# A change to a kernel

A Trainium2 kernel in raw Bass. Each change is traced through the code before it is run; then its result is given, and at the end why.

## The inputs

The reference program's inputs, by name, type and shape:

~~~text
x: float32 [128, 128, 256]
ctx_1024: float32 [128, 128, 256]
L0_xattn_wq_w: float32 [256, 256]
L0_xattn_wq_b: float32 [256]
L0_xattn_wk_w: float32 [256, 256]
L0_xattn_wk_b: float32 [256]
L0_xattn_wv_w: float32 [256, 256]
L0_xattn_wv_b: float32 [256]
L0_xattn_wo_w: float32 [256, 256]
L0_xattn_wo_b: float32 [256]
L0_ffn_gate_w: float32 [256, 16]
L0_ffn_gate_b: float32 [16]
L0_ffn_shared_wg: float32 [256, 128]
L0_ffn_shared_wu: float32 [256, 128]
L0_ffn_shared_wd: float32 [128, 256]
L0_ffn_experts_wg: float32 [16, 256, 128]
L0_ffn_experts_wu: float32 [16, 256, 128]
L0_ffn_experts_wd: float32 [16, 128, 256]
~~~

## The kernel

This version passes the check below. Parts that the changes do not touch are left out, as marked.

~~~python
import concourse.bass as bass
from concourse import mybir
import math
from contextlib import ExitStack
fp32 = mybir.dt.float32
fp16 = mybir.dt.float16
bf16 = mybir.dt.bfloat16
u32 = mybir.dt.uint32
i32 = mybir.dt.int32
ALU = mybir.AluOpType
ACT = mybir.ActivationFunctionType
AX = mybir.AxisListType
P = 128
# ... lines 14 to 17 left out
class Batch:
    def __init__(self, turn, offset, batches, unroll=2):
        self.turn, self.offset, self.batches, self.unroll = turn, offset, batches, unroll
        self.number = turn * unroll + offset
        self.slot = offset % 2
        self.slot4 = offset % 4
        self.slot8 = offset % 8
    def before(self, n):
        return Batch(self.turn, self.offset - n, self.batches, self.unroll)
    def exists(self):
        return not isinstance(self.number, int) or 0 <= self.number < self.batches
def after(engine, signal, batch, each=1, nth=None):
    if batch.exists():
        nth = each if nth is None else nth
        engine.wait_ge(signal, batch.turn * (batch.unroll * each) + batch.offset * each + nth)
def landed(engine, signals, batch, each=16):
# ... lines 34 to 37 left out
def after_up_to(engine, signal, batch, each=1):
# ... lines 39 to 42 left out
def quad_of(batch):
    return Batch(batch.turn, batch.offset // 4, batch.batches // 4, batch.unroll // 4)
# ... lines 45 to 48 left out
def of_pair(pair, j):
    return Batch(pair.turn, 2 * pair.offset + j, 2 * pair.batches, 2 * pair.unroll)
# ... lines 51 to 55 left out
def xattn_moe_kernel(nc, x, ctx_t, wq_t, wq_b, wk_t, wk_b, wv_t, wv_b, wo_t, wo_b,
                     gate_w, gate_b, shared_gu, shared_d, experts_gu, experts_d, out):
    TOKENS, D = x.shape
    BATCHES = TOKENS // P
    E = gate_w.shape[1]
    I = shared_d.shape[0]
    DC = D // P
    HC = 4
    PARTS = 2
    SPLIT = 96
    FIRST = (0, SPLIT)
    COUNT = (SPLIT, BATCHES - SPLIT)
# ... lines 68 to 75 left out
    assert all(n % TURN == 0 for n in PART_TILES) and SPLIT % 4 == 0
# ... lines 77 to 83 left out
    QUAD = 4 * P
    LEAD = 8
    SLOTS = H // 2
    PAIRS = BATCHES // 2
    DRAIN = BATCHES + LEAD
# ... lines 89 to 95 stand in the diff
        for i in range(DRAIN + EARLY // 2):
            step(Batch(0, i, BATCHES, 8))
            if i >= DRAIN:
                for n in range(2 * (i - DRAIN), 2 * (i - DRAIN) + 2):
                    tile_step(Batch(0, n, TILES, TURN))
    def for_experts_and_last(tile_step, last_step):
        taken = 0
        for n in range(EARLY, TILES + LAG + 1):
            tile_step(Batch(0, n, TILES, TURN))
            due = max(0, n + 1 - LAST0) * (SPLIT // 2 - HELD) // (TILES + LAG + 1 - LAST0)
            for q in range(taken, due):
                last_step(Batch(0, q, PAIRS, 4))
            taken = due
        for q in range(taken, PAIRS + 4):
            last_step(Batch(0, q, PAIRS, 4))
# ... lines 111 to 113 left out
    halves_dram = nc.dram_tensor("halves", [2, 4, 3, P, QUAD], fp16).ap()
    with ExitStack() as stack:
        def sb(name, shape, dt=fp32):
            return stack.enter_context(nc.sbuf_tensor(name, shape, dt))
        def pb(name, shape, dt=fp32):
            return stack.enter_context(nc.psum_tensor(name, shape, dt))
        def sem(name):
            return stack.enter_context(nc.semaphore(name))
        wq_sb = sb("wq_sb", [P, DC, D])
        wk_sb = sb("wk_sb", [P, DC, D])
        wv_sb = sb("wv_sb", [P, DC, D])
        wo_sb = sb("wo_sb", [P, DC, D])
        router_sb = sb("router_sb", [P, DC, E])
        gu_sb = sb("gu_sb", [P, DC, 2 * I])
        sd_sb = sb("sd_sb", [P, D])
        eg_sb = sb("eg_sb", [P, E, DC, 2 * I])
        ed_sb = sb("ed_sb", [P, E, D])
        qk_bias = sb("qk_bias", [P, 4])
        wo_b_row = sb("wo_b_row", [1, D])
        gate_b_row = sb("gate_b_row", [1, E])
        bv_col = sb("bv_col", [P, DC])
        bv_rep = sb("bv_rep", [P, DC, P])
# ... lines 136 to 144 left out
        ident = sb("ident", [P, P])
        ident_bf = sb("ident_bf", [P, P], bf16)
        earlier = sb("earlier", [P, P], bf16)
        pick = sb("pick", [P, HC, P], bf16)
        minus_half = sb("minus_half", [P, 1])
        region_start = sb("region_start", [P, PARTS, E])
        slot_all = sb("slot_all", [P, BATCHES, TOP_K])
        expert_all = sb("expert_all", [P, BATCHES, TOP_K])
        kept = sb("kept", [P, BATCHES, 5])
        gate_all = kept[:, :, 0:TOP_K]
# ... lines 155 to 160 stand in the diff
        x_res = [sb(f"x_res{n}", [P, D]) for n in range(8)]
        xn = two("xn", [P, D])
        c_t = two("c_t", [P, DC, QUAD])
        xn_t = two("xn_t", [P, DC, QUAD])
        qk_hi = [sb(f"qk_hi{n}", [P, QUAD], fp16) for n in range(4)]
        qk_lo = [sb(f"qk_lo{n}", [P, QUAD], fp16) for n in range(4)]
        q_room, k_room = two("q_room", [P, SLOTS * QUAD // 2]), two("k_room", [P, SLOTS * QUAD // 2])
        q_t = [room[:].bitcast(fp16).rearrange("p (j t) -> p j t", j=SLOTS) for room in q_room]
        k_t = [room[:].bitcast(fp16).rearrange("p (j t) -> p j t", j=SLOTS) for room in k_room]
# ... lines 170 to 181 left out
        o_t = two("o_t", [P, DC, P])
        x1 = two("x1", [P, D])
        xn2 = [sb(f"xn2_{n}", [P, WIDE]) for n in range(4)]
        xn2_t = two("xn2_t", [P, DC, P])
# ... lines 186 to 210 left out
        gate_sum = sb("gate_sum", [P, BATCHES])
        def carved(room, first, n, shape=(P, D)):
            width = math.prod(shape[1:])
            tiles = [room[:, first + k * width:first + (k + 1) * width] for k in range(n)]
            return tiles if len(shape) == 2 else [a.rearrange("p (c t) -> p c t", c=shape[1]) for a in tiles]
        xe = x_sb
        xe_t = [room[:, :, 2 * P:3 * P] for room in xn_t]
        te, ge = ([room[:, n, 3 * P:3 * P + I] for room in xn_t] for n in range(2))
        he_t = carved(k_room[0], 0, 2, (P, I))
        now_gu = carved(probs[0][:].rearrange("p r c t -> p (r c t)"), 0, 4, (P, DC, 2 * I))
        now_d = carved(v_room, 10 * D, 6)
        ye = carved(probs[1][:].rearrange("p r c t -> p (r c t)"), 0, 8)
        tsh, gsh, hsh_t = (carved(v_room, 4 * n * I, 2, (P, 2 * I)) for n in range(3))
        pair = (P, 2, D)
        y_back = [two_rows for room in q_room for two_rows in carved(room, 0, 2, (P, 2, TOP_K * D))]
        xn3, part = carved(k_room[1], 0, 2, pair), carved(k_room[1], 4 * D, 2, pair)
        total = carved(v_room, 12 * I, 2, pair)
        x1_back = [half for room in c_t for half in carved(room[:].rearrange("p c t -> p (c t)"), 0, 2, pair)]
        xn3_t = [room[:, :, 0:2 * P] for room in xn_t]
# ... lines 230 to 236 stand in the diff
        ps_wo = b6[:, 0:D]
        ps_ot = b6[:, D:2 * D].rearrange("p (c t) -> p c t", c=DC)
        ps_xn = b7[:, 0:D].rearrange("p (c t) -> p c t", c=DC)
        ps_x2 = b7[:, D:2 * D].rearrange("p (c t) -> p c t", c=DC)
        ps_rank = b7[:, 0:E]
        ps_router = b7[:, E:2 * E]
        ps_mt = ps_s[:, 3, :].bitcast(bf16)[:, 0:P]
# ... lines 244 to 252 stand in the diff
        ps_repeated = [b4[:, 0:TC[0] * P], b7[:, 3 * P:3 * P + TC[1] * P]]
        wk_in, wq_in, wv_in, w_in, w_in2 = (sem(n) for n in ("wk_in", "wq_in", "wv_in", "w_in", "w_in2"))
        consts, setup_v, setup_p, setup_pe, setup_done = (
            sem(n) for n in ("consts", "setup_v", "setup_p", "setup_pe", "setup_done"))
# ... lines 257 to 260 left out
        halves_out = [sem(f"halves_out{n}") for n in range(4)]
# ... lines 262 to 264 left out
        names = """stats1_done mv1_done ve1_done rstd1_done xn_done x_res_done
            xn_turned xnt_kept proj_made hi_done lo_done v_made v_done
# ... lines 267 to 274 left out
            centred_done xn3_done both_done xn3_turned xn3_kept gsh_made tsh_done gsh_done hsh_done
            shared_made part_done part2_done
            total_done""".split()
        S = {n: sem(n) for n in names}
# ... lines 279 to 283 left out
        block = stack.enter_context(nc.Block())
# ... lines 285 to 293 left out
            return list(values)
        @block.sync
        def _(sp):
# ... lines 297 to 302 stand in the diff
                             ).then_inc(c_in[q.slot], 16)
# ... lines 304 to 328 stand in the diff
                                 ).then_inc(qk_in[kind][q.slot], 16)
            def fill(n, first, last):
                for e in range(first, last):
                    sp.dma_start(xs_dram[n][e * REGION[n]:e * REGION[n] + P, :], zeros[:]).then_inc(zeroed, 16)
            def load_expert(e):
                if e == 0:
                    sp.dma_start(gu_sb[:], chunked(shared_gu)).then_inc(w_in2, 16)
                    sp.dma_start(sd_sb[:], shared_d).then_inc(w_in2, 16)
                sp.dma_start(eg_sb[:, e], chunked(experts_gu[e])).then_inc(w_in2, 16)
# ... lines 338 to 347 stand in the diff
                if 0 <= i.number - 7 < FILLS:
                    sp.wait_ge(consts, 3)
                    fill(0, E * (i.number - 7) // FILLS, E * (i.number - 6) // FILLS)
                if i.number >= 32 and i.number % 4 == 0 and (i.number - 32) // 4 < E:
                    fill(1, (i.number - 32) // 4, (i.number - 32) // 4 + 1)
                    load_expert((i.number - 32) // 4)
# ... lines 354 to 361 stand in the diff
                    for n in range(len(xe)):
                        load_tile(Batch(0, n, TILES, TURN))
            first_rows = []
# ... lines 365 to 378 left out
            def tile_step(i):
# ... lines 380 to 382 left out
                if i.number == LAST0 - 8:
                    for n in range(2):
                        sp.wait_ge(x1_out[n], BATCHES // 2 * 16)
                    for n in range(2):
                        load_x1(Batch(0, n, PAIRS, 4))
            def load_y(q):
# ... lines 389 to 393 left out
                sp.dma_start(y_back[q.slot4],
                             ys_dram[bass.ds(q.number * (4 * P), 4 * P), :].rearrange("(j p k) d -> p j (k d)", j=2, k=TOP_K)
                             ).then_inc(y_in[q.slot4], 16)
            def load_x1(q):
                after(sp, S["both_done"], q.before(4))
                sp.dma_start(x1_back[q.slot4], pair_rows(x1_dram, q)).then_inc(x1_in[q.slot4], 16)
            def last_step(i):
# ... lines 401 to 405 left out
                if o.exists():
                    after(sp, S["total_done"], o)
                    sp.dma_start(pair_rows(out, o), total[o.slot]).then_inc(total_out[o.slot], 16)
# ... lines 409 to 413 left out
        def _(pool):
# ... lines 415 to 418 left out
            g.memset(minus_half[:], -0.5).then_inc(consts, 1)
# ... lines 420 to 431 left out
            m.then_inc(consts, 1)
            pool.wait_ge(consts, 2)
            def stand(b, k):
                after(pool, stood[k], b.before(1))
                g.tensor_tensor(spare_pool[k][:], minus_half[:], minus_half[:], ALU.add).then_inc(stood[k], 1)
# ... lines 437 to 447 left out
            def scatter(b, k):
                g.indirect_dma_start(
                    xs_dram[part_of(b)][:, :], bass.IndirectOffsetOnAxis(ap=slot_int[b.slot4][:, k:k + 1], axis=0),
                    xn2[b.slot4][:], None).then_inc(sent[k], 16)
# ... lines 452 to 471 left out
            g.memset(ones_e[:], 1.0).then_inc(consts, 1)
            def step(i):
                n, r, w, k, q = i.before(-1), i.before(5), i.before(LEAD + 2), i.before(LEAD + 4), i.before(LEAD + 5)
# ... lines 475 to 479 left out
                if r.exists():
                    if isinstance(i.number, int) and r.number == 0:
# ... lines 482 to 484 left out
                    g.tensor_tensor(x_res[r.slot8][:], x_sb[r.slot8][:, 0:D], attn_bias[:],
                                    ALU.add).then_inc(S["x_res_done"], 1)
                if n.exists():
                    norm_pow(n, ve1, mv1, S["ve1_done"], S["xn_done"], S["rstd1_done"])
# ... lines 489 to 498 left out
            def tile_step(i):
                d = i.before(LAG)
                if d.exists():
                    after(pool, S["dest_done"], four_of(d))
                    after(pool, S["ye_done"], d)
                    g.indirect_dma_start(
                        ys_dram[:, :], bass.IndirectOffsetOnAxis(
                            ap=dest[four_of(d).slot4][:, d.slot4:d.slot4 + 1], axis=0),
# ... lines 507 to 509 left out
            for_attention(step, tile_step)
            for_experts_and_last(tile_step, last_step)
        @block.scalar
        def _(act):
# ... lines 514 to 522 stand in the diff
                    after(act, S["pv_made"], s.before(2))
                    a.activation(probs[s.slot][:, pair:pair + 2, :, :],
                                 ps_s[:, pair:pair + 2, :].rearrange("p r (c t) -> p r c t", c=HC),
                                 ACT.Exp, scale=DH ** -0.5).then_inc(S["probs_done"], 1)
                if w.exists():
                    after(act, S["ot_made"], w)
                    after(act, S["wo_made"], w.before(2))
                    copy(o_t[w.slot][:], ps_ot).then_inc(S["ot_kept"], 1)
                if o.exists():
                    after(act, S["pv_made"], o)
                    after(act, S["o_turned"], o.before(2))
                    copy(o_un[o.slot][:], ps_pv).then_inc(S["pv_kept"], 1)
                if s.exists():
                    after(act, S["max_turned"], s)
                    after(act, S["shifted_made"], s.before(2), 4)
                    copy(max_t[s.slot][:], ps_mt).then_inc(S["max_kept"], 1)
                if p.exists():
# ... lines 540 to 542 left out
                    copy(xn2_t[p.slot][:], ps_x2).then_inc(S["x2_kept"], 1)
                if i.exists():
                    after(act, S["xn_turned"], i)
                    after(act, S["x2_turned"], p)
                    after(act, S["proj_made"], Batch(i.turn, 4 * (i.offset // 4) - 5, BATCHES, i.unroll))
                    copy(xn_t[(i.offset // 4) % 2][:, :, i.slot4 * P:(i.slot4 + 1) * P], ps_xn).then_inc(S["xnt_kept"], 1)
                if s.exists():
                    exps(0)
                if s.exists():
                    exps(2)
                if p.exists():
                    after(act, S["topv_done"], p)
# ... lines 555 to 569 stand in the diff
                    after(act, S["pv_made"], b.before(8))
                    copy(v_sb[b.slot8][:, :, 0:DH], ps_v.rearrange("p (h w) -> p h w", h=H)
                         ).then_inc(S["v_done"], 1)
                if w.exists():
# ... lines 574 to 577 left out
            def tile_step(i):
                t, d = i.before(1), i.before(LAG)
                if d.exists():
                    after(act, S["ye_made"], d)
                    landed(act, ye_out, d.before(8))
                    copy(ye[d.slot8], pe_y).then_inc(S["ye_done"], 1)
                if i.exists():
                    after(act, S["xe_turned"], i)
                    after(act, S["ge_made"], i.before(2))
                    copy(xe_t[i.slot][:], pe_xe[i.slot]).then_inc(S["xe_kept"], 1)
                if t.exists():
                    after(act, S["ge_made"], t)
                    after(act, S["ge_done"], t.before(2))
                    a.activation(te[t.slot][:], pe_gu[t.slot][:, 0:P], ACT.Tanh, scale=0.5
                                 ).then_inc(S["te_done"], 1)
            def last_step(i):
# ... lines 594 to 596 left out
                if i.exists():
                    landed(act, x1_in, i)
                    after(act, S["xn3_turned"], i.before(2))
                    for j in range(2):
                        b = of_pair(i, j)
                        m = a.activation(xn3[i.slot][:, j, :], x1_back[i.slot4][:, j, :], ACT.Identity,
                                         bias=of_batch(b, 2), scale=of_batch(b, 3))
                    m.then_inc(S["xn3_done"], 1)
                    after(act, S["part_done"], i.before(4))
                    for j in range(2):
                        b = of_pair(i, j)
                        m = a.activation(both[b.slot8][:], x1_back[i.slot4][:, j, :], ACT.Identity,
                                         bias=of_batch(b, 2), scale=of_batch(b, 4))
                    m.then_inc(S["both_done"], 1)
# ... lines 611 to 622 stand in the diff
        def _(dve):
            v = nc.vector
            def stand(slot):
                v.memset(spare_dve[slot][:], 0.0)
            dve.wait_ge(consts, 1)
# ... lines 628 to 631 left out
            v.tensor_scalar(ident[:], col_iota[:], row_iota[:, 0:1], None, ALU.is_equal)
# ... lines 633 to 635 left out
            def turn_biases():
                dve.wait_ge(consts, 2)
                dve.wait_ge(w_in, 16 * 5)
                v.tensor_copy(bv_rep[:], bv_col[:, :].unsqueeze(2).to_broadcast([P, DC, P])).then_inc(setup_p, 1)
            def keep_biases():
                dve.wait_ge(setup_pe, 1)
                v.tensor_copy(attn_bias[:], b6[:, 0:D])
                v.tensor_copy(gate_bias[:], b6[:, D:D + E]).then_inc(setup_done, 1)
# ... lines 644 to 652 left out
            def normalise(b, source, target, mv, ready, done):
                after(dve, ready, b)
                v.tensor_scalar(target[b.offset % len(target)][:, 0:D], source[b.offset % len(source)][:, 0:D], mv[b.slot][:, 0:1],
                                mv[b.slot][:, 2:3], ALU.subtract, ALU.mult).then_inc(done, 1)
            def normalise_x(b):
                after(dve, S["xn_turned"], b.before(2))
                normalise(b, x_sb, xn, mv1, S["rstd1_done"], S["xn_done"])
            first_batch = Batch(0, 0, BATCHES)
            landed(dve, x_in, first_batch)
            v.bn_stats(stats1[0][:], x_sb[0][:, 0:D]).then_inc(S["stats1_done"], 1)
            moments(first_batch, stats1, mv1, "stats1_done", "mv1_done", "xn_done")
            with_eps(first_batch, mv1, ve1, "mv1_done", "ve1_done", "rstd1_done")
            dve.wait_ge(setup_v, 2)
            for c in range(HC):
                v.tensor_scalar(pick[:, c, :], row_mod4[:, 0:1].to_broadcast([P, P]), float(c),
# ... lines 668 to 674 stand in the diff
                    after(dve, S["max_lo_done"], s.before(2))
                    v.tensor_reduce(neg_max[s.slot][:, pair:pair + 2, :],
                                    ps_s[:, pair:pair + 2, :].rearrange("p r (c t) -> p r c t", c=HC),
                                    axis=AX.X, op=ALU.max, negate=True).then_inc(S["max_taken"], 1)
# ... lines 679 to 689 left out
                if w.exists():
                    after(dve, S["wo_made"], w)
                    after(dve, S["x_res_done"], w)
# ... lines 693 to 701 left out
                if n.exists():
                    moments(n, stats1, mv1, "stats1_done", "mv1_done", "xn_done")
# ... lines 704 to 753 left out
                if k.exists():
# ... lines 755 to 758 left out
                    v.tensor_copy(slot_int[k.slot4][:], slot_all[:, bass.ds(k.number, 1), :].rearrange("p a b -> p (a b)")
# ... lines 760 to 768 left out
                if p.exists():
# ... lines 770 to 775 left out
                                    expert_all[:, bass.ds(p.number, 1), :].rearrange("p a b -> p (a b)").unsqueeze(2).to_broadcast([P, TOP_K, E]),
                                    ALU.is_equal).then_inc(S["chosen_done"], 1)
                    after(dve, S["chosen_done"], p)
# ... lines 779 to 789 stand in the diff
                if 0 <= 3 * (i.number - BATCHES - 4) <= DIGITS + 3:
                    for n in range(3):
                        turn_step(0, 3 * (i.number - BATCHES - 4) + n)
            def table_step(g, n):
                along = lambda t: t.unsqueeze(2).to_broadcast([P, TC[g], E])
                across = lambda t: t.unsqueeze(1).to_broadcast([P, TC[g], E])
                if n == 0:
                    dve.wait_ge(S["counted"], g + 1)
                    dve.wait_ge(consts, 3)
# ... lines 799 to 802 left out
                elif n == 1:
                    m = v.tensor_scalar_add(count_int[g][:], rows_of[g][:], float(P - 1))
                elif n == 2:
                    m = v.tensor_scalar(tiles_int[g][:], count_int[g][:], P.bit_length() - 1, None, ALU.logical_shift_right)
                elif n == 3:
                    m = v.tensor_copy(tiles[g][:], tiles_int[g][:])
                elif n == 4:
                    m = v.tensor_tensor_scan(tiles_end[g][:], ones_e[:], tiles[g][:], 0.0, ALU.mult, ALU.add)
                elif n == 5:
# ... lines 812 to 814 left out
                elif n == 6:
                    m = v.scalar_tensor_tensor(back[g][:], tiles[g][:], float(P), rows_of[g][:], ALU.mult, ALU.subtract)
                elif n == 7:
# ... lines 818 to 820 left out
                elif n == 8:
                    m = v.tensor_scalar(tile_iota[g][:], tile_iota[g][:], last_tile[g][:, 0:1], None, ALU.min)
                elif n == 9:
                    m = v.tensor_tensor(per_tile[g][:, 0], across(tiles_end[g][:]), along(tile_iota[g][:]), ALU.is_le)
                elif n == 10:
                    v.tensor_tensor(per_tile[g][:, 1], per_tile[g][:, 0], across(tiles[g][:]), ALU.mult)
                    m = v.tensor_tensor(per_tile[g][:, 2], across(final[g][:]), along(tile_iota[g][:]), ALU.is_equal)
                elif n == 11:
# ... lines 829 to 874 left out
            def finish_kept(n):
                if n == 0:
                    dve.wait_ge(S["norm_kept"], BATCHES)
                    v.scalar_tensor_tensor(kept[:, :, 2], kept[:, :, 2], -1.0, kept[:, :, 3], ALU.mult, ALU.mult)
                    v.tensor_scalar_add(kept[:, :, 4], kept[:, :, 3], 1.0).then_inc(S["norm_ready"], 1)
                if n == 1:
                    dve.wait_ge(S["gate_exp"], BATCHES)
# ... lines 882 to 933 left out
            def tile_step(i):
# ... lines 935 to 937 left out
                if i.slot4 == 0 and i.exists():
# ... lines 939 to 941 left out
                if i.slot4 == 0 and i.exists():
                    place_rows(i)
                if t.exists():
                    after(dve, S["te_done"], t)
                    v.scalar_tensor_tensor(ge[t.slot][:], te[t.slot][:], 1.0, pe_gu[t.slot][:, 0:I],
                                           ALU.add, ALU.mult).then_inc(S["ge_done"], 1)
                if i.slot4 == 0 and i.exists():
                    set_rows(i)
                if t.exists():
                    after(dve, S["ge_done"], t)
                    after(dve, S["ye_made"], t.before(2))
                    v.scalar_tensor_tensor(he_t[t.slot][:], ge[t.slot][:], 0.5, pe_gu[t.slot][:, I:2 * I],
# ... lines 954 to 960 left out
            def last_step(i):
                t, d = i.before(1), i.before(2)
                if d.exists():
                    after(dve, S["both_done"], d)
                    after(dve, S["total_done"], d.before(2))
                    landed(dve, y_in, d)
                    for j in range(2):
                        b = of_pair(d, j)
                        m = v.scalar_tensor_tensor(part[d.slot][:, j, :], y_back[d.slot4][:, j, 0:D], of_batch(b, 0), both[b.slot8][:],
                                                   ALU.mult, ALU.add)
                    m.then_inc(S["part_done"], 1)
# ... lines 972 to 978 stand in the diff
                    for j in range(2):
                        b = of_pair(d, j)
                        m = v.scalar_tensor_tensor(part[d.slot][:, j, :], y_back[d.slot4][:, j, D:2 * D], of_batch(b, 1),
                                                   part[d.slot][:, j, :], ALU.mult, ALU.add)
                    m.then_inc(S["part2_done"], 1)
# ... lines 984 to 996 stand in the diff
            for_experts_and_last(tile_step, last_step)
        @block.tensor
        def _(pe):
            t = nc.tensor
            t_ = nc.tensor.transpose
            def mm(dst, left, right, first=True, last=True, shared=False):
                return t.matmul(dst, left, right, start=first, stop=last, skip_group_check=shared)
            pe.wait_ge(setup_v, 2)
            def make_biases():
                pe.wait_ge(w_in, 16 * 5)
                pe.wait_ge(setup_p, 1)
                for c in range(DC):
                    mm(b6[:, 0:D], bv_rep[:, c, :], wo_sb[:, c, :], c == 0, False)
# ... lines 1010 to 1016 stand in the diff
                    q = quad_of(s).slot
                    return q_t[q][g, 2 * c + r // 2, tokens], k_t[q][g, 2 * c + r // 2, tokens]
                def scores(pair):
                    after(pe, S["probs_done"], s.before(1), 2, pair // 2 + 1)
                    for c in range(HC):
                        for r in (pair, pair + 1):
                            q, k = halves(r, c)
# ... lines 1024 to 1029 stand in the diff
                    scores(0)
                    scores(2)
                if w.exists():
                    after(pe, S["o_done"], w)
                    after(pe, S["x1_done"], w.before(1))
                    for c in range(DC):
                        m = t.transpose(ps_ot[:, c, :], o_sb[w.slot][:, c * P:(c + 1) * P], ident[:])
                    m.then_inc(S["ot_made"], 1)
                if o.exists():
                    after(pe, S["probs_done"], o, 2)
                    after_up_to(pe, S["v_done"], i.before(4))
                    for c in range(HC):
                        for r in range(4):
                            g = slice(32 * r, 32 * r + 32)
                            m = mm(ps_pv[g, c, :], v_sb[o.slot8][:, 4 * c + r, :], probs[o.slot][:, r, c, :])
                    m.then_inc(S["pv_made"], 1)
                if w.exists():
                    after(pe, S["ot_kept"], w)
                    for c in range(DC):
                        m = mm(ps_wo, o_t[w.slot][:, c, :], wo_sb[:, c, :], c == 0, c == DC - 1)
# ... lines 1050 to 1054 left out
                if i.exists():
                    after(pe, S["xn_done"], i)
                    for c in range(DC):
                        m = t.transpose(ps_xn[:, c, :], xn[i.slot][:, c * P:(c + 1) * P], ident[:])
                    m.then_inc(S["xn_turned"], 1)
                if p.exists():
                    after(pe, S["xn2_done"], p)
                    for c in range(DC):
                        m = t.transpose(ps_x2[:, c, :], xn2[p.slot4][:, c * P:(c + 1) * P], ident[:])
# ... lines 1064 to 1068 left out
                if o.exists():
                    after(pe, S["pv_kept"], o)
                    for c in range(HC):
                        m = t.transpose(b5[:, c * P:(c + 1) * P], o_un[o.slot][:, c, :], ident[:])
                    m.then_inc(S["o_turned"], 1)
                if s.exists():
                    after(pe, S["max_kept"], s)
                    for c in range(HC):
                        for r in range(4):
                            q, key_rows = halves(r, c)
                            mm(ps_s[:, r, c * P:(c + 1) * P], key_rows, q, c == 0, False, True)
                    for c in range(HC):
                        for r in range(4):
                            g = slice(32 * r, 32 * r + 32)
                            m = mm(ps_s[:, r, c * P:(c + 1) * P], pick[g, c, :], max_t[s.slot][g, :],
# ... lines 1084 to 1086 left out
                if k.exists():
# ... lines 1088 to 1091 left out
                    mm(ps_rank, earlier[:], chosen_bf[k.slot][:], True, False)
                    mm(ps_rank, ones_bf[:], seen[part_of(k)][:], False, True).then_inc(S["rank_made"], 1)
                    if k.number == SPLIT + 1:
                        mm(ps_count, ones_bf[:], seen[0][:]).then_inc(S["counted"], 1)
                if p.exists():
                    after(pe, S["x2_kept"], p)
                    after(pe, S["xnt_kept"], i)
# ... lines 1099 to 1118 stand in the diff
                    make_biases()
                    pe.wait_ge(wv_in, 16)
                if b.exists():
                    after_first(pe, (S["o_done"], o), (S["v_done"], b.before(1)))
                    for c in range(DC):
                        m = mm(ps_v, c_t[quad_of(b).slot][:, c, b.slot4 * P:(b.slot4 + 1) * P], wv_sb[:, c, :],
                               c == 0, c == DC - 1)
                    m.then_inc(S["v_made"], 1)
                if i.number == BATCHES + 3:
                    pe.wait_ge(S["lo_done"], BATCHES)
                    turn_tables(0)
                if i.number == BATCHES + 5:
                    spread_repeated(0)
            def turn_tables(g):
                pe.wait_ge(S["table"], g * TABLE_STEPS + COLUMN_STEPS)
                for c in range(TC[g]):
                    m = mm(ps_rows[g][:, c * P:(c + 1) * P], table_col[g][:, 1, c:c + 1], ident[:])
                m.then_inc(S["tables_turned"], 1)
                spread_table(g, 0, ps_experts[g])
            def spread_table(g, n, table):
                for c in range(TC[g]):
                    m = mm(table[:, c * P:(c + 1) * P], table_col[g][:, n, c:c + 1].to_broadcast([P, P]), ident[:])
# ... lines 1141 to 1145 left out
            def tile_step(i):
                t, d = i.before(1), i.before(LAG)
                if i.number == 0:
                    pe.wait_ge(w_in2, (2 * E + 2) * 16)
                    pe.wait_ge(S["probs_done"], 2 * BATCHES)
                if i.number == EARLY:
                    pe.wait_ge(S["seen_done"], BATCHES)
                    pe.wait_ge(S["rank_done"], BATCHES)
                    pe.wait_ge(S["biased_done"], BATCHES)
                    mm(ps_count, ones_bf[:], seen[1][:]).then_inc(S["counted"], 1)
# ... lines 1156 to 1159 left out
                if d.exists():
                    after(pe, S["he_done"], d)
                    after(pe, S["ye_done"], d.before(1))
                    mm(pe_y, he_t[d.slot][:], now_d[d.number % 6]).then_inc(S["ye_made"], 1)
                if i.exists():
                    landed(pe, xe_in, i)
                    after(pe, S["xe_kept"], i.before(2))
                    for c in range(DC):
                        m = t_(pe_xe[i.slot][:, c, :], xe[i.slot8][:, c * P:(c + 1) * P], ident[:])
                    m.then_inc(S["xe_turned"], 1)
                if t.exists():
# ... lines 1171 to 1173 left out
                    for n in range(2):
                        for c in range(DC):
                            m = mm(pe_gu[t.slot][:, n * P:(n + 1) * P], now_gu[t.slot4][:, c, n * I:(n + 1) * I],
                                   xe_t[t.slot][:, c, :], c == 0, c == DC - 1)
                    m.then_inc(S["ge_made"], 1)
            def last_step(i):
                t, d = i.before(1), i.before(2)
                if i.number == 0:
                    for name in ("lo_done", "o_done", "v_done", "ot_kept", "x1_done"):
                        pe.wait_ge(S[name], BATCHES)
# ... lines 1184 to 1207 stand in the diff
def kernel(**inputs):
    import numpy as np
    import concourse.bacc as bacc
# ... lines 1211 to 1215 left out
    D = x.shape[-1]
# ... lines 1217 to 1219 left out
    arrays = {
# ... lines 1221 to 1223 left out
        "wv_t": turned("L0_xattn_wv_w"), "wv_b": np.ascontiguousarray(a["L0_xattn_wv_b"].reshape(-1, P).T),
# ... lines 1225 to 1233 left out
    operands = [nc.dram_tensor(name, value.shape, fp32, kind="ExternalInput").ap() for name, value in arrays.items()]
    out = nc.dram_tensor("out", (x.shape[0] * x.shape[1], D), fp32, kind="ExternalOutput").ap()
# ... lines 1236 to 1238 left out
~~~

## The check

Each version is built for the chip and then run in the instruction-level simulator with its race detector on. The run must end, and the outputs must be finite and agree with the reference within bounds. A version can fail by a data race, a semaphore race, a deadlock, NaN or inf, wrong values, a read of memory that it has not written, or a refusal by the build. The simulator fills memory that was never written with NaN and refuses most reads of bytes that still belong to an earlier tile.

## Change 1, to the kernel above

~~~diff
--- before.py
+++ after.py
@@ -89,7 +89,12 @@
     EARLY = 10
     LAST0 = PART_TILES[0] + LAG + 3
     HELD = 2
+    TAIL0 = SPLIT // 2 - HELD + 2
     WIDE = D + 2
+    def projections_at(i):
+        if i.number < 6:
+            return [Batch(0, n, BATCHES, 8) for n in {2: (0,), 3: (1, 2, 3)}.get(i.number, ())]
+        return [i.before(2)] if i.before(2).exists() else []
     def part_of(batch):
         return int(batch.number >= SPLIT)
     def for_attention(step, tile_step):
@@ -155,6 +160,7 @@
         seen = [sb(f"seen{n}", [P, E], bf16) for n in range(PARTS)]
         def two(name, shape, dt=fp32):
             return [sb(f"{name}{n}", shape, dt) for n in range(2)]
+        spare_act = sb("spare_act", [P, 1])
         spare_pool, spare_dve = two("spare_pool", [P, 1]), two("spare_dve", [P, 1])
         x_all = sb("x_all", [P, 8, WIDE])
         x_sb = [x_all[:, n, :] for n in range(8)]
@@ -230,7 +236,8 @@
         both = x_res
         ps_s = pb("ps_s", [P, 4, 512])
         b4, b5, b6, b7 = (pb(f"b{n}", [P, 512]) for n in (4, 5, 6, 7))
-        ps_proj = b4[:, :]
+        def ps_proj(job):
+            return ps_s[:, job.slot4, :] if job.number < 4 else b4[:, :]
         ps_pv = b5[:, :].rearrange("p (c t) -> p c t", c=HC)
         ps_o = b5[:, :].rearrange("p (c r w) -> p c r w", c=HC, r=4)
         ps_v = b5[:, 0:D]
@@ -244,9 +251,16 @@
         pe_xe = [ps_s[:, n, 0:D].rearrange("p (c t) -> p c t", c=DC) for n in range(2)]
         pe_gu = [ps_s[:, 2 + n, 0:2 * P] for n in range(2)]
         pe_y = b4[:, 0:D]
-        pe_sh = b5[:, :]
-        pe_gsh = b6[:, :]
-        pe_xn3 = b7[:, :].rearrange("p (c t) -> p c t", c=DC)
+        def paired(q, bank, second):
+            return second if q.number >= TAIL0 and q.number % 2 else bank[:, :]
+        def pe_sh(q):
+            return paired(q, b5, ps_s[:, 0, :])
+        def pe_gsh(q):
+            return paired(q, b6, ps_s[:, 1, :])
+        def pe_xn3(q):
+            return paired(q, b7, ps_s[:, 2, :]).rearrange("p (c t) -> p c t", c=DC)
+        def room_of(q):
+            return q.before(1) if q.number <= TAIL0 else q.before(2)
         ps_count = b7[:, 2 * E:3 * E]
         ps_rows = [b4[0:1, 0:TC[0] * P], b7[0:1, 0:TC[1] * P]]
         ps_experts = [b4[:, 2 * P:2 * P + TC[0] * P], b7[:, 2 * P:2 * P + TC[1] * P]]
@@ -297,6 +311,10 @@
             chunked = lambda w: w.rearrange("(c p) n -> p c n", p=P)
             def load_x(n):
                 sp.dma_start(x_sb[n.slot8][:, 0:D], rows(x, n)).then_inc(x_in[n.slot8], 16)
+            def load_x_when_free(n):
+                after(sp, S["x_res_done"], n.before(8))
+                after(sp, S["xn_done"], n.before(8))
+                load_x(n)
             def load_ctx(q):
                 tokens = bass.ds(q.number * QUAD, QUAD)
                 sp.dma_start(c_t[q.slot][:], ctx_t[:, tokens].rearrange("(c p) t -> p c t", p=P)
@@ -304,25 +322,27 @@
             load_x(Batch(0, 0, BATCHES))
             sp.dma_start(wk_sb[:], chunked(wk_t)).then_inc(wk_in, 16)
             load_ctx(Batch(0, 0, BATCHES // 4))
-            for b in (1, 2):
+            for b in (1, 2, 3):
                 load_x(Batch(0, b, BATCHES))
             sp.dma_start(qk_bias[:, 0:2], wk_b).then_inc(wk_in, 16)
-            sp.dma_start(wv_sb[:], chunked(wv_t)).then_inc(wv_in, 16)
             sp.dma_start(wq_sb[:], chunked(wq_t)).then_inc(wq_in, 16)
             sp.dma_start(qk_bias[:, 2:4], wq_b).then_inc(wq_in, 16)
+            sp.dma_start(wv_sb[:], chunked(wv_t)).then_inc(wv_in, 16)
             for dst, src in ((bv_col[:], wv_b), (wo_sb[:], chunked(wo_t)), (wo_b_row[:], wo_b), (gate_b_row[:], gate_b),
                              (router_sb[:], chunked(gate_w))):
                 sp.dma_start(dst, src).then_inc(w_in, 16)
-            def keep_halves(job):
+            def write_halves(job):
                 kind, q = job.slot4, quad_of(job)
-                room, stacked, group = halves_dram[q.slot, kind], (k_t, q_t)[kind // 2][q.slot], 64 * (kind % 2)
+                room = halves_dram[q.slot, kind]
                 after(sp, S["lo_done"], job)
-                writes = ((0, qk_hi), (1, qk_lo), (2, qk_hi))[:3 if kind < 2 else 2]
-                for block, half in writes:
+                for block, half in ((0, qk_hi), (1, qk_lo), (2, qk_hi))[:3 if kind < 2 else 2]:
                     if kind == 0 and block == 2:
                         after(sp, S["shifted_made"], job.before(5), 4)
                     sp.dma_start(room[block], half[kind][:]).then_inc(halves_out[kind], 16)
-                after(sp, halves_out[kind], q, 16 * len(writes))
+            def read_halves(job):
+                kind, q = job.slot4, quad_of(job)
+                room, stacked, group = halves_dram[q.slot, kind], (k_t, q_t)[kind // 2][q.slot], 64 * (kind % 2)
+                after(sp, halves_out[kind], q, 48 if kind < 2 else 32)
                 for n, block in enumerate((0, 1) if kind < 2 else (0, 0)):
                     sp.dma_start(stacked[group + 32 * n:group + 32 * n + 32],
                                  room[block:block + 2].rearrange("a (d j) t -> (a d) j t", j=SLOTS)
@@ -338,10 +358,8 @@
                 sp.dma_start(ed_sb[:, e], experts_d[e]).then_inc(w_in2, 16)
             def step(i):
                 job, w, n = i.before(3), i.before(LEAD + 2), i.before(-3)
-                if n.exists():
-                    after(sp, S["x_res_done"], n.before(8))
-                    after(sp, S["xn_done"], n.before(8))
-                    load_x(n)
+                if n.exists() and n.number not in (3, 8):
+                    load_x_when_free(n)
                 if i.slot4 == 3 and i.before(-1).exists():
                     after(sp, S["v_made"], i.before(4))
                     load_ctx(quad_of(i.before(-1)))
@@ -354,8 +372,17 @@
                 if w.exists():
                     after(sp, S["x1_done"], w)
                     sp.dma_start(rows(x1_dram, w), x1[w.slot][:]).then_inc(x1_out[w.slot], 16)
-                if job.exists():
-                    keep_halves(job)
+                if i.number == 4:
+                    first_jobs = [Batch(0, k, BATCHES, 8) for k in range(4)]
+                    for k in (1, 2, 3):
+                        write_halves(first_jobs[k])
+                    for k in (1, 2):
+                        read_halves(first_jobs[k])
+                    load_x_when_free(Batch(0, 8, BATCHES, 8))
+                    read_halves(first_jobs[3])
+                elif job.exists() and job.number in (0, *range(4, BATCHES)):
+                    write_halves(job)
+                    read_halves(job)
                 if i.number == DRAIN - 1:
                     sp.wait_ge(S["x_res_done"], BATCHES)
                     sp.wait_ge(S["xn_done"], BATCHES)
@@ -514,9 +541,11 @@
             a = nc.scalar
             def copy(dst, src):
                 return a.activation(dst, src, ACT.Copy)
+            act.wait_ge(consts, 1)
+            copy(spare_act[:], minus_half[:])
             act.wait_ge(setup_v, 1)
             def step(i):
-                job, b, s, o = i.before(2), i.before(3), i.before(LEAD), i.before(LEAD + 1)
+                b, s, o = i.before(3), i.before(LEAD), i.before(LEAD + 1)
                 w, p = i.before(LEAD + 2), i.before(LEAD + 3)
                 def exps(pair):
                     after(act, S["shifted_made"], s, 4, pair + 2)
@@ -555,15 +584,15 @@
                     a.activation(kept[:, bass.ds(p.number, 1), 0:2],
                                  top_v[p.slot][:, 0:TOP_K].rearrange("p (a b) -> p a b", a=1),
                                  ACT.Exp, scale=-1.0).then_inc(S["gate_exp"], 1)
-                if job.exists():
+                for job in projections_at(i):
                     kind = job.slot4
-                    if isinstance(job.number, int) and job.number == 0:
+                    if job.number == 0:
                         act.wait_ge(wk_in, 32)
-                    if isinstance(job.number, int) and job.number == 2:
+                    if job.number == 2:
                         act.wait_ge(wq_in, 32)
                     after(act, S["proj_made"], job)
                     after(act, halves_out[kind], quad_of(job).before(1), 48 if kind < 2 else 32)
-                    a.activation(qk_hi[kind][:], ps_proj, ACT.Identity, bias=qk_bias[:, kind:kind + 1]
+                    a.activation(qk_hi[kind][:], ps_proj(job), ACT.Identity, bias=qk_bias[:, kind:kind + 1]
                                  ).then_inc(S["hi_done"], 1)
                 if b.exists():
                     after(act, S["v_made"], b)
@@ -611,12 +640,12 @@
                 if t.exists():
                     after(act, S["gsh_made"], t)
                     after(act, S["gsh_done"], t.before(2))
-                    a.activation(tsh[t.slot][:], pe_gsh[:, 0:2 * P], ACT.Tanh, scale=0.5
+                    a.activation(tsh[t.slot][:], pe_gsh(t)[:, 0:2 * P], ACT.Tanh, scale=0.5
                                  ).then_inc(S["tsh_done"], 1)
                 if i.exists():
                     after(act, S["xn3_turned"], i)
                     after(act, S["gsh_made"], i.before(2))
-                    copy(xn3_t[i.slot], pe_xn3).then_inc(S["xn3_kept"], 1)
+                    copy(xn3_t[i.slot], pe_xn3(i)).then_inc(S["xn3_kept"], 1)
             for_attention(step, tile_step)
             for_experts_and_last(tile_step, last_step)
         @block.vector
@@ -668,7 +697,7 @@
                                 None, ALU.is_equal)
             normalise_x(first_batch)
             def step(i):
-                n, job, s, o = i.before(-1), i.before(2), i.before(LEAD), i.before(LEAD + 1)
+                n, s, o = i.before(-1), i.before(LEAD), i.before(LEAD + 1)
                 w, p, k = i.before(LEAD + 2), i.before(LEAD + 3), i.before(LEAD + 4)
                 def maxima(pair):
                     after(dve, S["scores_made"], s, 2, pair // 2 + 1)
@@ -779,11 +808,11 @@
                     after(dve, S["seen_done"], p.before(2))
                     v.tensor_tensor(chosen_bf[p.slot][:], chosen[p.slot][:, 0, :], chosen[p.slot][:, 1, :],
                                     ALU.add).then_inc(S["chosen_bf_done"], 1)
-                if job.exists():
+                for job in projections_at(i):
                     kind = job.slot4
                     after(dve, S["hi_done"], job)
                     after(dve, halves_out[kind], quad_of(job).before(1), 48 if kind < 2 else 32)
-                    v.scalar_tensor_tensor(qk_lo[kind][:], ps_proj, qk_bias[:, kind:kind + 1], qk_hi[kind][:],
+                    v.scalar_tensor_tensor(qk_lo[kind][:], ps_proj(job), qk_bias[:, kind:kind + 1], qk_hi[kind][:],
                                            ALU.add, ALU.subtract).then_inc(S["lo_done"], 1)
                 if k.exists() and 0 <= 2 * (k.number - SPLIT - 1) < TABLE_STEPS:
                     table_step(0, 2 * (k.number - SPLIT - 1) + 1)
@@ -972,7 +1001,7 @@
                 if t.exists():
                     after(dve, S["tsh_done"], t)
                     after(dve, S["hsh_done"], t.before(2))
-                    v.scalar_tensor_tensor(gsh[t.slot][:], tsh[t.slot][:], 1.0, pe_gsh[:, 0:2 * P],
+                    v.scalar_tensor_tensor(gsh[t.slot][:], tsh[t.slot][:], 1.0, pe_gsh(t)[:, 0:2 * P],
                                            ALU.add, ALU.mult).then_inc(S["gsh_done"], 1)
                 if d.exists():
                     after(dve, S["part_done"], d)
@@ -984,13 +1013,13 @@
                 if t.exists():
                     after(dve, S["gsh_done"], t)
                     after(dve, S["shared_made"], t.before(2))
-                    v.scalar_tensor_tensor(hsh_t[t.slot][:], gsh[t.slot][:], 0.5, pe_gsh[:, 2 * P:4 * P],
+                    v.scalar_tensor_tensor(hsh_t[t.slot][:], gsh[t.slot][:], 0.5, pe_gsh(t)[:, 2 * P:4 * P],
                                            ALU.mult, ALU.mult).then_inc(S["hsh_done"], 1)
                 if d.exists():
                     after(dve, S["part2_done"], d)
                     after(dve, S["shared_made"], d)
                     landed(dve, total_out, d.before(2))
-                    v.tensor_tensor(total[d.slot].rearrange("p j d -> p (j d)"), pe_sh,
+                    v.tensor_tensor(total[d.slot].rearrange("p j d -> p (j d)"), pe_sh(d),
                                     part[d.slot].rearrange("p j d -> p (j d)"), ALU.add
                                     ).then_inc(S["total_done"], 1)
             for_attention(step, tile_step)
@@ -1010,7 +1039,7 @@
                 mm(b6[:, 0:D], ones_row[:], wo_b_row[:], False, True)
                 mm(b6[:, D:D + E], ones_row[:], gate_b_row[:]).then_inc(setup_pe, 1)
             def step(i):
-                job, b, s, o = i.before(2), i.before(3), i.before(LEAD), i.before(LEAD + 1)
+                b, s, o = i.before(3), i.before(LEAD), i.before(LEAD + 1)
                 w, p, k = i.before(LEAD + 2), i.before(LEAD + 3), i.before(LEAD + 4)
                 def halves(r, c):
                     g, tokens = slice(64 * (r % 2), 64 * (r % 2) + 64), slice(s.slot4 * P, (s.slot4 + 1) * P)
@@ -1024,6 +1053,8 @@
                             m = mm(ps_s[:, r, c * P:(c + 1) * P], q, k)
                     m.then_inc(S["scores_made"], 1)
                 if s.exists():
+                    if s.number == 0:
+                        pe.wait_ge(S["lo_done"], 4)
                     if s.slot4 == 0:
                         for kind in range(4):
                             landed(pe, qk_in[kind], quad_of(s), 32)
@@ -1099,20 +1130,21 @@
                     for c in range(DC):
                         m = mm(ps_router, xn2_t[p.slot][:, c, :], router_sb[:, c, :], c == 0, c == DC - 1)
                     m.then_inc(S["logits_made"], 1)
-                if job.exists():
+                for job in projections_at(i):
                     kind, q = job.slot4, quad_of(job)
                     weights, source = ((wk_sb, c_t), (wq_sb, xn_t))[kind // 2]
-                    if isinstance(job.number, int) and job.number == 0:
+                    if job.number == 0:
                         pe.wait_ge(wk_in, 32)
-                    if isinstance(job.number, int) and job.number == 2:
+                    if job.number == 2:
                         pe.wait_ge(wq_in, 32)
                     if kind == 0:
                         landed(pe, c_in, q)
                     if kind == 2:
                         after(pe, S["xnt_kept"], job.before(-1))
-                    after(pe, S["lo_done"], job.before(1))
+                    if job.number > 4:
+                        after(pe, S["lo_done"], job.before(1))
                     for c in range(DC):
-                        m = mm(ps_proj, weights[:, c, (kind % 2) * P:(kind % 2 + 1) * P], source[q.slot][:, c, :],
+                        m = mm(ps_proj(job), weights[:, c, (kind % 2) * P:(kind % 2 + 1) * P], source[q.slot][:, c, :],
                                c == 0, c == DC - 1)
                     m.then_inc(S["proj_made"], 1)
                 if isinstance(i.number, int) and i.number == 3:
@@ -1184,24 +1216,24 @@
                     pe.wait_ge(S["tables_kept"], 2 * PARTS)
                 if t.exists():
                     after(pe, S["xn3_kept"], t)
-                    after(pe, S["hsh_done"], t.before(1))
+                    after(pe, S["hsh_done"], room_of(t))
                     for n in range(2):
                         for c in range(DC):
-                            m = mm(pe_gsh[:, n * 2 * P:(n + 1) * 2 * P], gu_sb[:, c, n * I:(n + 1) * I],
+                            m = mm(pe_gsh(t)[:, n * 2 * P:(n + 1) * 2 * P], gu_sb[:, c, n * I:(n + 1) * I],
                                    xn3_t[t.slot][:, c, :], c == 0, c == DC - 1)
                     m.then_inc(S["gsh_made"], 1)
                 if i.exists():
                     after(pe, S["xn3_done"], i)
-                    after(pe, S["xn3_kept"], i.before(1))
+                    after(pe, S["xn3_kept"], room_of(i))
                     for c in range(DC):
                         for j in range(2):
-                            m = t_(pe_xn3[:, c, j * P:(j + 1) * P], xn3[i.slot][:, j, c * P:(c + 1) * P], ident[:])
+                            m = t_(pe_xn3(i)[:, c, j * P:(j + 1) * P], xn3[i.slot][:, j, c * P:(c + 1) * P], ident[:])
                     m.then_inc(S["xn3_turned"], 1)
                 if d.exists():
                     after(pe, S["hsh_done"], d)
-                    after(pe, S["total_done"], d.before(1))
+                    after(pe, S["total_done"], room_of(d))
                     for j in range(2):
-                        m = mm(pe_sh[:, j * D:(j + 1) * D], hsh_t[d.slot][:, j * P:(j + 1) * P], sd_sb[:])
+                        m = mm(pe_sh(d)[:, j * D:(j + 1) * D], hsh_t[d.slot][:, j * P:(j + 1) * P], sd_sb[:])
                     m.then_inc(S["shared_made"], 1)
             for_attention(step, tile_step)
             for_experts_and_last(tile_step, last_step)
~~~

### Trace

1. The diff in order:
 - Adds `TAIL0` and `projections_at`.
 - Adds `spare_act` [P,1].
 - `ps_proj(job)` gives ps_s bank 0..3 for jobs 0..3, b4 otherwise.
 - `pe_sh/pe_gsh/pe_xn3` become functions that may return ps_s banks 0/1/2, with `room_of`.
 - SP: prologue loads x 3, wq goes before wv, `keep_halves` splits into write and read, and step 4 is special.
 - ACT: a first copy after `consts`, then job loops.
 - DVE: job loops.
 - PE: job loops, a wait `lo_done` 4 at s=0, and the `lo_done` wait only for job > 4.
 - Tail: waits use `room_of` in place of `before(1)`.

2. Job schedule. `projections_at` gives step 2: job 0; step 3: jobs 1, 2, 3; steps 4 and 5: none; step 6: job 4; step 20: job 18; step BATCHES+1: the last job. Each job appears once and in order, so `proj_made`, `hi_done` and `lo_done` still reach n+1 for job n. The built jobs use unroll 8 and turn 0, the same as `i`, so `after` gives the same values.

3. Inputs of jobs 1 to 3 at PE step 3. Job 2 waits `xnt_kept` for `job.before(-1)`, batch 3, value 4. PE transposes batch 3 earlier in step 3, and ACT copies it in its step 3 before its job loop. No cycle. Job 1 reads c_t[0], landed at job 0. `wq_in` 32 comes from two prologue DMAs with no wait before them. `wv_in` is awaited only after the loop.

4. Does dropping `lo_done` for jobs 1..4 let a bank be overwritten? Jobs 0..3 write four separate ps_s banks, none used before. Job 4 is b4's first projection; job 5 waits `lo_done` 5. ACT reads bank k, then `hi_done` lets DVE read it, while PE writes other banks. The Trainium skill's page on PSUM makes a collision a matter of the same bank and quadrant, so different banks are clean.

5. Who next writes ps_s? Scores of s=0 at step 8, behind `pe.wait_ge(S["lo_done"], 4)`. That value comes from the DVE read of job 3, itself after ACT's read. Closed for all four banks, since DVE signals the jobs in order.

6. Source reuse. xn_t[0] is rewritten at step 8 after `proj_made` of batch 8-5=3, value 4. At step 12 the value is 8, job 7, run at PE step 9. c_t[0] is reloaded at SP step 7 after `v_made` of batch 3; PE makes that at step 6, behind jobs 0 and 1. Closed.

7. Halves on SP. Step 3: job 0, `lo_done` 1, write and read. Step 4: writes 1, 2, 3 (`lo_done` 2, 3, 4 from DVE step 3), reads 1 and 2, loads x 8, reads 3. Steps 5 and 6 have jobs 2 and 3, excluded from the set. Step 7: job 4, produced at step 6. Each read waits its own kind's count, 48 or 32. ACT and DVE, before reusing qk_hi/qk_lo[0] for job 4, wait `halves_out[0]` 48, issued at SP step 3; kind 1 at step 7 needs SP step 4's writes, which precede the x wait. PE's `qk_in` wait at s=0 still gets its increments.

8. x loads: prologue 0..3; step 0 skips n=3; steps 1..4 load 4..7; step 4 later loads 8; step 5 skips 8; step 6 loads 9. Can the earlier wait for x 8 deadlock? It needs `x_res_done` 1 from Pool step 5, which handles r=0 before its n=6. That in turn rests on the biases: PE `make_biases` at step 3 needs `w_in` 80 from the prologue, and DVE `keep_biases` needs `setup_pe`. Pool steps up to 4 need x no later than 5 through `norm_pow`; x 7 is already issued. The place of `keep_biases` in DVE's step is not printed, but PE step 3 now has no `lo_done` wait before `make_biases`, so either side of the job loop is free of a cycle. Overwriting x_sb[0] is guarded by both `x_res_done` and `xn_done`.

9. ACT step 3 against PE: ACT waits `proj_made` 2..4, all made before PE's biases and v. It copies v of batch 0 afterwards, and PE step 4 waits for that. Straight chain.

10. New ACT copy: reads `minus_half` after `consts` 1. The printed memset of `minus_half` increments `consts`, then `m` increments it before `pool.wait_ge(consts, 2)`, and `ones_e` brings 3. With a total of 3, `minus_half` is the first, on the same Pool queue as the second; the Trainium skill's PSUM page calls that queue strict FIFO, but its GPSIMD page warns that cores may run ahead of each other, so order of data rests on completion, which requires all eight cores. DVE already waits on the same value. Could 1 be met by `m`? Each completion joins the eight cores, and every core takes instructions in queue order, so the first completes no later than the second. `spare_act` has no reader. SBUF grows by one [P,1] fp32 tensor.

11. Tail numbers: SPLIT=96, TAIL0 = 48-2+2 = 48. In the joined loop `due` reaches 46 at n = TILES+LAG. So last steps 46 onward follow every tile step. The first ps_s use is pe_xn3(49) at last step 49; then pe_gsh(49) at 50 and pe_sh(49) at 51.

12. Can a tile still be reading ps_s then? PE's final tile part waits `he_done` for tile TILES-1. That DVE op reads pe_gu after ge, which waits ACT's te; so banks 2 and 3 are free. The gu matmul consumes xe_t, copied from banks 0 and 1 by ACT. The wait for that copy falls in omitted lines 1171 to 1173, unchanged, and the passing version needs it. PE is beyond all of this before step 46.

13. `room_of`: q=47 waits 46 (same bank). q=48 is even, back in b7, waits 47, which used b7. q=49 uses ps_s and waits 47. q=50 uses b7 and waits 48, its last user. q=51 waits 49. The parity is right for all three functions. For q=0, `before(1)` does not exist and nothing is awaited.

14. Did the stronger `before(1)` also protect SBUF slots? xn3_t write waits `gsh_made` of i-2; tsh waits `gsh_done` t-2; gsh waits `hsh_done` t-2; hsh_t waits `shared_made` t-2; xn3 waits `xn3_turned` i-2; total waits `total_out` d-2. Each two-slot buffer has its own guard. Waits only weaken, so no new cycle appears.

15. Shapes: `ps_s[:, n, :]` and `bank[:, :]` are both [P,512] fp32, 2 KiB, one bank; matmul outputs and ACT/DVE reads are legal there. Each DVE op keeps one PSUM tensor input. Two completed groups per gsh bank follow each other, so clearing bits loses no data.

16. Weighing: the riskiest access is scores of batch 0 over the early projections in ps_s, closed by `pe.wait_ge(S["lo_done"], 4)`; next is pe_xn3(49) over tile banks, closed by the last `he_done` wait. What remains is omitted lines that might still use an old name, for which no printed sign exists. The forecast is that the version passes.

Verdict before the run: it passes the check (chance of passing: 87 in 100).

### Result

The version passed the check. It also gave the right result on a Trainium2 chip.

## Why change 1 passed

A near version failed with a data race:

~~~text
PsumBankConflict: PSUM bank conflict (core 0): PE WRITE(b6) and the earlier DVE READ(b6) both use PSUM bank 6, partitions 0-31, and nothing orders them: the earlier instruction is DVE instruction #6010 and engine PE is only synchronized with DVE instructions through #6004.
[cut]
~~~

From that version to this one:

~~~diff
--- before.py
+++ after.py
@@ -261,5 +261,5 @@
             return paired(q, b7, ps_s[:, 2, :]).rearrange("p (c t) -> p c t", c=DC)
         def room_of(q):
-            return q.before(1) if q.number < TAIL0 else q.before(2)
+            return q.before(1) if q.number <= TAIL0 else q.before(2)
         ps_count = b7[:, 2 * E:3 * E]
         ps_rows = [b4[0:1, 0:TC[0] * P], b7[0:1, 0:TC[1] * P]]
~~~

The tail change is most fragile where the two-bank alternation starts. `paired` moves only odd pairs from `TAIL0 = SPLIT // 2 - HELD + 2` = 48 onward. Pair 47 therefore still uses b5, b6 and b7, pair 48 uses them too, and pair 49 is the first in ps_s. Pair 48 must wait for pair 47, while pair 50 need wait only for pair 48. `return q.before(1) if q.number <= TAIL0 else q.before(2)` gives exactly that.

The near version had `<`, so `room_of` of pair 48 was pair 46. PE's `pe_gsh(48)` matmul then waited only for `hsh_done` of 46, while DVE could still read `pe_gsh(47)` for `gsh` or `hsh_t`. The message reports PE WRITE(b6) against an earlier unordered DVE READ(b6). It gives no pair number, so this pairing is likely; the differing line leaves no other first candidate. With `<=`, the wait is `hsh_done` of 47, DVE's last read of that bank.

The rule comes from the message. The Trainium skill's PSUM page agrees: two engines must not be in one bank and quadrant together.

At the other end, `pe.wait_ge(S["lo_done"], 4)` holds batch 0's scores off the four early projections in ps_s. No run without that line is shown (not run).

The trace in hindsight. Step 13 decided it: pair 48 waits 47, pair 50 waits 48, which is the boundary the near version got wrong. Step 5 closed the early ps_s reuse.

Three steps rested on left-out lines or a guess. Step 8 did not see where `keep_biases` stands in DVE's step. Step 10 took `minus_half` to be the first `consts` increment "With a total of 3", and guessed the order of completions. Step 12 left the wait before the gu matmul to omitted lines.

The pass settles those for the checker, along with step 16's doubt about old names; for the chip there is only the one right result.

To carry over. When a change lets alternate work items use a second PSUM bank from some index on, list the bank of each item around that index and check that each wait names the last user of the same bank, or that an earlier wait of that engine already covers it, above all for the first item at the switch.
